# A change to a kernel

A Trainium2 kernel in Tile for eight cores. Each change is traced through the code before it is run; then its result is given, and at the end why.

## The inputs

From the reference program:

~~~python
kernel_name = 'mk_adaln_d1_jaxref_r4_15fa87'
_drawn_inputs = setup_float32
def setup_float32(seed: int=0):
    np.random.seed(seed)
    _w = jnp.asarray
    def _L0_attn_setup():
        import jax, jax.numpy as jnp
        import numpy as np
        import math
        B, L, D, H = (32, 128, 1024, 32)
        HD = D // H
        key = jax.random.key(0)
        ks = jax.random.split(key, 9)
        s = 1.0 / math.sqrt(D)
        return {'x': jax.random.normal(ks[0], (B, L, D), jnp.float32), 'Wq': jax.random.normal(ks[1], (D, D), jnp.float32) * s, 'bq': jax.random.normal(ks[2], (D,), jnp.float32) * s, 'Wk': jax.random.normal(ks[3], (D, D), jnp.float32) * s, 'bk': jax.random.normal(ks[4], (D,), jnp.float32) * s, 'Wv': jax.random.normal(ks[5], (D, D), jnp.float32) * s, 'bv': jax.random.normal(ks[6], (D,), jnp.float32) * s, 'Wo': jax.random.normal(ks[7], (D, D), jnp.float32) * s, 'bo': jax.random.normal(ks[8], (D,), jnp.float32) * s}
    _L0_attn_in = _L0_attn_setup()
    def _L0_ffn_setup():
        import jax, jax.numpy as jnp
        import numpy as np
        LORA_SCALE = 16.0 / jnp.sqrt(16.0)
        TOP_K = 2
        key = jax.random.key(0)
        k1, k2, k3, k4 = jax.random.split(key, 4)
        B_, S, D, O, E, R = (4, 512, 1024, 1024, 4, 16)
        x = jax.random.normal(k1, (B_, S, D), dtype=jnp.float32)
        router_w = jax.random.normal(k2, (E, D), dtype=jnp.float32) * 0.02
        A = jax.random.normal(k3, (E, R, D), dtype=jnp.float32) * 0.02
        B = jax.random.normal(k4, (O,), dtype=jnp.float32)
        B = jax.random.normal(k4, (E, O, R), dtype=jnp.float32) * 0.02
        return {'x': x, 'router_w': router_w, 'A': A, 'B': B}
    _L0_ffn_in = _L0_ffn_setup()
    _L0_c = _w((lambda *s: np.random.randn(*s).astype(np.float32) * 0.05)(4, 1024))
    _L0_wmod = _w((lambda *s: np.random.randn(*s).astype(np.float32) * 0.05)(1024, 6 * 1024) * 1024 ** (-0.5))
    _d = {'L0_attn_x': _L0_attn_in['x'], 'L0_attn_Wq': _L0_attn_in['Wq'], 'L0_attn_bq': _L0_attn_in['bq'], 'L0_attn_Wk': _L0_attn_in['Wk'], 'L0_attn_bk': _L0_attn_in['bk'], 'L0_attn_Wv': _L0_attn_in['Wv'], 'L0_attn_bv': _L0_attn_in['bv'], 'L0_attn_Wo': _L0_attn_in['Wo'], 'L0_attn_bo': _L0_attn_in['bo'], 'L0_ffn_router_w': _L0_ffn_in['router_w'], 'L0_ffn_A': _L0_ffn_in['A'], 'L0_ffn_B': _L0_ffn_in['B'], 'L0_c': _L0_c, 'L0_wmod': _L0_wmod}
    _x0 = _d['L0_attn_x']
    _d['L0_attn_x'] = jax.random.normal(jax.random.fold_in(jax.random.key(0), 1), (4, 1024, 1024), dtype=_x0.dtype)
    del _x0
    return _d
def setup_float32(seed=0):
    import zlib
    import numpy as np
    out = dict(_drawn_inputs(seed))
    spreads = {}
    factors = {'L0_attn_bq': 61.738, 'L0_attn_bk': 64.0, 'L0_attn_bv': 6.779, 'L0_attn_bo': 7.477}
    for name, (base, spread) in spreads.items():
        noise = np.random.default_rng([zlib.crc32(name.encode()), seed]).standard_normal(out[name].shape)
        drawn = base * np.exp(spread * noise) if base else spread * noise
        out[name] = jnp.asarray(drawn.astype(out[name].dtype))
    for name, factor in factors.items():
        out[name] = (out[name] * factor).astype(out[name].dtype)
    return out
def setup_inputs():
    return {k: jnp.asarray(v).astype(jnp.bfloat16) for k, v in setup_float32(0).items()}
~~~

## The kernel

This version passes the check below.

~~~python
import concourse.bass as bass
from concourse import mybir
from concourse.masks import make_identity
A = mybir.AluOpType
AF = mybir.ActivationFunctionType
BF = mybir.dt.bfloat16
F32 = mybir.dt.float32
G8 = [list(range(8))]
def input_shard_spec():
    return {}
NC = 4
LORA_SCALE = 4.0
EPS = 1e-5
def kernel(tc, ins, outs):
    nc = tc.nc
    V, S, G, T, SY = nc.vector, nc.scalar, nc.gpsimd, nc.tensor, nc.sync
    x_in = ins["L0_attn_x"]
    out = outs[0]
    pid_s = SY.partition_id()
    half_s = SY.snap(pid_s % 2)
    batch_s = SY.snap(pid_s // 2)
    slot_s = SY.snap((pid_s // 2) * 2)
    pid_v = V.partition_id()
    slot_v = V.snap((pid_v // 2) * 2)
    half_v = V.snap((pid_v % 2) * 128)
    batch_v = V.snap(pid_v // 2)
    from contextlib import ExitStack
    with ExitStack() as st:
        E = st.enter_context
        const = E(tc.sbuf_pool(name="const", bufs=1))
        keep = E(tc.sbuf_pool(name="keep", bufs=1))
        work = E(tc.sbuf_pool(name="work", bufs=2))
        ppool = E(tc.sbuf_pool(name="ppool", bufs=5))
        small = E(tc.sbuf_pool(name="small", bufs=4))
        dram = E(tc.tile_pool(name="dram", bufs=1, space=bass.MemoryType.DRAM))
        psS = E(tc.psum_pool(name="psS", bufs=2))
        psA = E(tc.psum_pool(name="psA", bufs=2))
        psM = E(tc.psum_pool(name="psM", bufs=2))
        woT = keep.tile([128, 8, 8, 128], BF, name="woT")
        modall = const.tile([128, 8, 24], F32, name="modall")
        at_recv = {}
        for c in range(NC):
            for g in range(4):
                if c < NC - 1:
                    at_recv[c, g] = dram.tile([8, 128, 256], BF, name=f"atr{c}{g}")
                else:
                    at_recv[c, g] = keep.tile([128, 8, 256], BF, name=f"atr{c}{g}")
        o_recv = [dram.tile([8, 128, 1024], BF, name="or0")]
        o_recv += [keep.tile([128, 8, 1024], BF, name=f"or{c}") for c in (1, 2)]
        or3 = keep.tile([128, 2, 8, 512], BF, name="or3")
        shared = [modall[:], woT[:]] + [at_recv[c, g][:] for c in range(NC) for g in range(4)]
        shared += [o[:] for o in o_recv] + [or3[:, 0], or3[:, 1]]
        cc = E(tc.collective(replica_groups=G8, shared_outs=shared, sems=2 + 4 * NC + NC + 1))
        sem_mod = cc.sems[0]
        sem_at = {(c, g): cc.sems[1 + c * 4 + g] for c in range(NC) for g in range(4)}
        sem_wo = cc.sems[-1]
        sem_o = [cc.sems[1 + 4 * NC + c] for c in range(NC + 1)]
        E(tc.manual_schedule())
        S.preload_act_table_set("natural_log_exp_and_others")
        ident = const.tile([128, 128], BF, name="ident")
        make_identity(nc, ident[:])
        ones = const.tile([128, 128], BF, name="ones")
        V.memset(ones[:], 1.0)
        eps = const.tile([128, 1], F32, name="eps")
        V.memset(eps[:], EPS)
        c32 = const.tile([32, 128], BF, name="c32")
        SY.dma_start(out=c32[:], in_=ins["L0_c"].rearrange("b (k p) -> (b k) p", p=128))
        or1f = o_recv[1][:].rearrange("p a b -> p (a b)")
        or2f = o_recv[2][:].rearrange("p a b -> p (a b)")
        or3f = or3[:].rearrange("p n a b -> p (n a b)")
        wmod = or2f[:, 0:6144].rearrange("p (k n) -> p k n", k=8)
        ar_raw = or2f[0:68, 6144:7168]
        b_raw = or2f[:, 7168:7680].rearrange("p (o e r) -> p o e r", o=8, e=4)
        wraw = {"q": or1f[:, 0:4096], "k": or1f[:, 4096:8192], "v": or3f[:, 0:4096]}
        wraw = {nm: w.rearrange("p (m d) -> p m d", m=4) for nm, w in wraw.items()}
        wo_raw = or3f[:, 4096:5120]
        dg = or3f[:, 5120:6144].rearrange("p (o c) -> p o c", o=8)
        sbB = or3f[:, 6144:7168].rearrange("p (o c) -> p o c", o=8)
        xt = {}
        def load_x(c):
            xt[c] = work.tile([128, 2, 1024], BF, name="xt")
            SY.dma_start(out=xt[c][:], in_=x_in[bass.ds(batch_s, 1), c * 256:(c + 1) * 256, :].rearrange("o (t p) d -> p (o t) d", p=128))
        def load_w(nm):
            SY.dma_start(out=wraw[nm], in_=ins[f"L0_attn_W{nm}"][bass.ds(half_s * 512, 512), :].rearrange("(m p) d -> p m d", p=128))
        load_w("q")
        brow = const.tile([4, 128], BF, name="brow")
        SY.dma_start(out=brow[:], in_=ins["L0_attn_bq"][bass.ds(half_s * 512, 512)].rearrange("(k p) -> k p", p=128))
        bvrow = const.tile([1, 512], BF, name="bvrow")
        SY.dma_start(out=bvrow[:], in_=ins["L0_attn_bv"][bass.ds(half_s * 512, 512)][None, :])
        wmod_v = ins["L0_wmod"].rearrange("(k p) n -> p k n", p=128)
        for h in range(2):
            SY.dma_start(out=wmod[:, 4 * h:4 * h + 4], in_=wmod_v[:, 4 * h:4 * h + 4, bass.ds(pid_s * 768, 768)])
        load_x(0)
        wT = {nm: keep.tile([128, 8, 512], BF, name=f"w{nm}T") for nm in ("q", "k", "v")}
        ev = [0]
        def evac(dst, src):
            ev[0] += 1
            if ev[0] % 2:
                S.activation(dst, src, AF.Copy)
            else:
                V.tensor_copy(dst, src)
        def w_transpose(nm):
            for kk in range(2):
                p = psS.tile([128, 4, 512], BF, name="s", tag="s")
                for k4 in range(4):
                    for m in range(4):
                        T.transpose(p[:, k4, m * 128:(m + 1) * 128],
                                    wraw[nm][:, m, (kk * 4 + k4) * 128:(kk * 4 + k4 + 1) * 128], ident[:])
                for hh in range(2):
                    evac(wT[nm][:, kk * 4 + hh * 2:kk * 4 + hh * 2 + 2, :], p[:, hh * 2:hh * 2 + 2, :])
        pt = psM.tile([128, 512], BF, name="m", tag="m")
        cs = const.tile([32, 128], BF, name="cs")
        ce = const.tile([32, 128], F32, name="ce")
        S.activation(ce[:], c32[:], AF.Exp, scale=-1.0)
        V.tensor_scalar(ce[:], ce[:], 1.0, None, op0=A.add)
        V.reciprocal(ce[:], ce[:])
        V.tensor_tensor(cs[:], ce[:], c32[:], op=A.mult)
        T.transpose(pt[:, 0:32], cs[:], ident[0:32, 0:32])
        T.transpose(pt[:, 32:36], brow[:], ident[0:4, 0:4])
        sT = const.tile([128, 4, 8], BF, name="sT")
        V.tensor_copy(sT[:], pt[:, 0:32].rearrange("p (b k) -> p b k", b=4))
        bqT = const.tile([128, 4], F32, name="bqT")
        V.tensor_copy(bqT[:], pt[:, 32:36])
        bvB = const.tile([128, 512], F32, name="bvB")
        pb = psM.tile([128, 512], F32, name="m", tag="m")
        T.matmul(pb[:], lhsT=ones[0:1, :], rhs=bvrow[:], start=True, stop=True)
        V.tensor_copy(bvB[:], pb[:])
        w_transpose("q")
        pm = psM.tile([128, 6, 4], F32, name="m", tag="m")
        for j in range(6):
            for k in range(8):
                T.matmul(pm[:, j, :], lhsT=wmod[:, k, j * 128:(j + 1) * 128], rhs=sT[:, :, k],
                         start=(k == 0), stop=(k == 7))
        mods = const.tile([128, 24], F32, name="mods")
        V.tensor_copy(mods[:], pm[:].rearrange("p j b -> p (j b)"))
        inc = cc.remote_dma_broadcast_einops(modall[:], mods[:], remote_sem=sem_mod, repeat="R p c -> S p R c")
        cc.wait_inc(sem_mod, inc, acquire=[modall[:]])
        for nm in ("k", "v"):
            V.tensor_copy(wraw[nm][0:1, 0, 0:1], mods[0:1, 0:1])
            load_w(nm)
        borow = const.tile([1, 1024], BF, name="borow")
        def load_rest():
            SY.dma_start(out=wo_raw, in_=ins["L0_attn_Wo"][bass.ds(pid_s * 128, 128), :])
            SY.dma_start(out=borow[:], in_=ins["L0_attn_bo"][None, :])
            SY.dma_start(out=ar_raw[0:64], in_=ins["L0_ffn_A"].rearrange("e r d -> (e r) d"))
            SY.dma_start(out=ar_raw[64:68], in_=ins["L0_ffn_router_w"][:, :])
            for e in range(4):
                SY.dma_start(out=b_raw[:, :, e, :], in_=ins["L0_ffn_B"][e].rearrange("(o p) r -> p o r", p=128))
        load_x(1)
        xn = {}
        def layernorm(c):
            xn[c] = xt[c]
            mv = small.tile([128, 2, 2], F32, name="mv")
            rs = small.tile([128, 2], F32, name="rs")
            for t in range(2):
                stt = small.tile([128, 2, 6], F32, name="stt")
                for i in range(2):
                    V.bn_stats(stt[:, i, :], xt[c][:, t, i * 512:(i + 1) * 512])
                    yield 400
                V.bn_aggr(mv[:, t], stt[:])
            S.activation(rs[:], mv[:, :, 1], AF.Ln, bias=eps[:])
            S.activation(rs[:], rs[:], AF.Exp, scale=-0.5)
            yield 300
            for t in range(2):
                V.tensor_scalar(xn[c][:, t, :], xt[c][:, t, :], mv[:, t, 0:1], rs[:, t:t + 1], op0=A.subtract, op1=A.mult)
        for _ in layernorm(0):
            pass
        w_transpose("k")
        mrt = const.tile([128, 48], F32, name="mrt")
        mr = mrt[:]
        V.tensor_copy(mr.rearrange("p (r j) -> p r j", r=8).unsqueeze(1),
                      modall[:].rearrange("p r (j b) -> p b r j", b=4)[:, bass.ds(batch_v, 1)])
        sa, sb = mr[:, 0:8], mr[:, 24:32]
        ca1 = const.tile([128, 8], F32, name="ca1")
        V.tensor_scalar(ca1[:], mr[:, 8:16], 1.0, None, op0=A.add)
        hT = {}
        def make_hT(c):
            hT[c] = work.tile([128, 8, 256], BF, name="hT")
            for q in range(2):
                p = psM.tile([128, 4, 256], BF, name="m", tag="m")
                for k4 in range(4):
                    k = q * 4 + k4
                    for t in range(2):
                        T.transpose(p[:, k4, t * 128:(t + 1) * 128], xn[c][:, t, k * 128:(k + 1) * 128], ident[:])
                for k4 in range(4):
                    k = q * 4 + k4
                    V.tensor_scalar(hT[c][:, k, :], p[:, k4, :], ca1[:, k:k + 1], sa[:, k:k + 1], op0=A.mult, op1=A.add)
                yield 550
        qT = keep.tile([128, 4, 1024], BF, name="qT")
        kT = keep.tile([128, 4, 1024], BF, name="kT")
        v_sb = keep.tile([128, 8, 512], BF, name="v_sb")
        def proj_qk(c, m):
            cs_ = slice(c * 256, (c + 1) * 256)
            p = psM.tile([128, 2, 256], F32, name="m", tag="m")
            for i, nm in enumerate(("q", "k")):
                for k in range(8):
                    T.matmul(p[:, i, :], lhsT=wT[nm][:, k, m * 128:(m + 1) * 128], rhs=hT[c][:, k, :],
                             start=(k == 0), stop=(k == 7))
                    if k % 4 == 3:
                        yield 450
            V.tensor_scalar(qT[:, m, cs_], p[:, 0, :], bqT[:, m:m + 1], None, op0=A.add)
            V.tensor_copy(kT[:, m, cs_], p[:, 1, :])
        def proj_v(c, t):
            p = psM.tile([128, 512], F32, name="m", tag="m")
            for k in range(8):
                T.matmul(p[:], lhsT=hT[c][:, k, t * 128:(t + 1) * 128], rhs=wT["v"][:, k, :],
                         start=(k == 0), stop=(k == 7))
                if k % 2 == 1:
                    yield 450
            V.tensor_tensor(v_sb[:, c * 2 + t, :], p[:], bvB[:], op=A.add)
        scale = 32 ** -0.5
        fillers = []
        def fill(ns, until=None):
            while fillers and (until is not None or ns > 0):
                key, gen = fillers[0]
                try:
                    ns -= next(gen)
                except StopIteration:
                    fillers.pop(0)
                    if until is not None and key == until:
                        return
            return ns
        done = set()
        def need(key):
            if any(k == key for k, _ in fillers):
                fill(0, until=key)
        later = []
        def after(n, fn):
            later.append([n, fn])
        def tick():
            for item in list(later):
                item[0] -= 1
                if item[0] <= 0:
                    later.remove(item)
                    item[1]()
        accs = {}
        prev = [None]
        credit = [0]
        def av(c, g, i, ps_):
            if i == 0:
                accs[c, g] = psA.tile([128, 2, 256], F32, name="acc", tag="a")
            acc = accs[c, g]
            last = i == c
            if last:
                need(("v", c, 1))
            for kk in range(2):
                kb = 2 * i + kk
                if last and kk == 1:
                    pc, qs = slice(256, 384), slice(128, 256)
                else:
                    pc, qs = slice(kk * 256, kk * 256 + 256), slice(0, 256)
                for what in range(2):
                    for h in range(4):
                        lhs = v_sb[:, kb, g * 128 + h * 32:g * 128 + h * 32 + 32] if what == 0 else ones[:, 0:32]
                        T.matmul(acc[h * 32:h * 32 + 32, what, qs], lhsT=lhs, rhs=ps_[h // 2][:, h % 2, pc],
                                 start=(kb == 0 and what == 0), stop=(last and kk == 1), skip_group_check=True,
                                 tile_position=(0, h * 32))
            if last:
                after(1, lambda: normalize(c, g, acc))
        def normalize(c, g, acc):
            rl = work.tile([128, 256], F32, name="rl")
            S.activation(rl[:], acc[:, 1, :], AF.Ln)
            S.activation(rl[:], rl[:], AF.Exp, scale=-1.0)
            on = work.tile([128, 256], BF, name="on", bufs=3)
            V.tensor_tensor(on[:], acc[:, 0, :], rl[:], op=A.mult)
            def send():
                dst = at_recv[c, g]
                pat = "R p q -> S R p q" if c < NC - 1 else "R p q -> S p R q"
                n = cc.remote_dma_broadcast_einops(dst[:], on[:], remote_sem=sem_at[c, g], repeat=pat)
                cc.wait_inc(sem_at[c, g], n, acquire=[dst[:]])
            after(1, send)
        def period(c, g, i, rate, wide):
            if i == 0:
                need(("qk", c, g))
            q0 = c * 256
            sps = [psS.tile([128, 2, 512], F32, name="s", tag="s") for _ in range(2)]
            pts = [ppool.tile([128, 2, 512], BF, name="pt") for _ in range(2)]
            def s_mm(kk, h):
                kb = 2 * i + kk
                if i == c and kk == 1:
                    so, qs = slice(256, 384), slice(q0 + 128, q0 + 256)
                else:
                    so, qs = slice(kk * 256, kk * 256 + 256), slice(q0, q0 + 256)
                r = h * 32
                T.matmul(sps[h // 2][:, h % 2, so], lhsT=kT[r:r + 32, g, kb * 128:(kb + 1) * 128],
                         rhs=qT[r:r + 32, g, qs], start=True, stop=True, tile_position=(r, 0))
            def soft(hp):
                w = 512 if i < c else 384
                S.activation(pts[hp][:, :, 0:w], sps[hp][:, :, 0:w], AF.Exp, scale=scale)
                if i == c:
                    dv = pts[hp][:].rearrange("p h (b q) -> p h b q", b=2)[:, :, :, 0:128]
                    G.affine_select(out=dv, in_=dv, pattern=[[0, 2], [0, 2], [1, 128]], compare_op=A.is_ge,
                                    fill=0.0, base=0, channel_multiplier=-1)
            if wide:
                for kk in range(2):
                    for h in range(4):
                        s_mm(kk, h)
                soft(0)
                soft(1)
                tick()
                credit[0] = fill(credit[0] + rate) or 0
            else:
                for hp in range(2):
                    for kk in range(2):
                        for hh in range(2):
                            s_mm(kk, hp * 2 + hh)
                    soft(hp)
                    if hp == 0:
                        credit[0] = fill(credit[0] + rate) or 0
                tick()
            if prev[0] is not None:
                av(*prev[0])
            prev[0] = (c, g, i, pts)
        def attention(c, rate, wide):
            for g in range(4):
                for i in range(c + 1):
                    period(c, g, i, rate, wide)
        def run(*gens):
            for g_ in gens:
                for _ in g_:
                    pass
        def pre(c):
            yield from layernorm(c)
            yield from make_hT(c)
            if c + 2 < NC:
                load_x(c + 2)
        def add_qkv(c):
            fillers.append((("hT", c), pre(c)))
            fillers.append((("qk", c, 0), proj_qk(c, 0)))
            for t in range(2):
                fillers.append((("v", c, t), proj_v(c, t)))
            for m in range(1, 4):
                fillers.append((("qk", c, m), proj_qk(c, m)))
        cb1 = const.tile([128, 8], F32, name="cb1")
        gates = {}
        def make_gates():
            V.tensor_scalar(cb1[:], mr[:, 32:40], 1.0, None, op0=A.add)
            for nm, off, fac in (("a", 16, 1.0), ("b", 40, LORA_SCALE)):
                sg = const.tile([128, 8], F32, name=f"sg{nm}")
                ab = const.tile([128, 8], F32, name=f"ab{nm}")
                gv = mr[:, off:off + 8]
                V.tensor_scalar(sg[:], gv, 0.0, 2.0, op0=A.is_ge, op1=A.mult)
                V.tensor_scalar(sg[:], sg[:], -1.0, fac, op0=A.add, op1=A.mult)
                V.scalar_tensor_tensor(ab[:], gv, -1.0, gv, op0=A.mult, op1=A.max)
                V.scalar_tensor_tensor(ab[:], ab[:], 0.25, sg[:], op0=A.max, op1=A.mult)
                gates[nm] = ab
        gaB = const.tile([128, 1024], BF, name="gaB")
        def wo_share():
            p = psM.tile([128, 8, 128], BF, name="m", tag="m")
            for k in range(8):
                T.transpose(p[:, k, :], wo_raw[:, k * 128:(k + 1) * 128], ident[:])
            wo_mine = const.tile([128, 8, 128], BF, name="wo_mine")
            V.tensor_copy(wo_mine[:], p[:])
            n = cc.remote_dma_broadcast_einops(woT[:], wo_mine[:], remote_sem=sem_wo, repeat="R p k o -> S p R k o")
            cc.wait_inc(sem_wo, n, acquire=[woT[:]])
            yield 560
        def wo_scale():
            make_gates()
            yield 300
            for o in range(8):
                V.tensor_scalar(dg[:, o, :], ident[:], gates["a"][:, o:o + 1], None, op0=A.mult)
            for i in range(2):
                p = psM.tile([128, 512], F32, name="m", tag="m")
                for o in range(4):
                    T.matmul(p[:, o * 128:(o + 1) * 128], lhsT=ones[:], rhs=dg[:, i * 4 + o, :], start=True, stop=True)
                V.tensor_copy(gaB[:, i * 512:(i + 1) * 512], p[:])
            V.tensor_tensor(bo_b[:], borow[:], gaB[0:1, :], op=A.mult)
            yield 600
            for o in range(8):
                V.tensor_tensor(woT[:, o], woT[:, o],
                                gaB[:, o * 128:(o + 1) * 128].unsqueeze(1).to_broadcast([128, 8, 128]), op=A.mult)
                yield 300
        bo_b = const.tile([1, 1024], BF, name="bo_b")
        aT = const.tile([128, 8, 68], BF, name="aT")
        aTs = const.tile([128, 8, 68], BF, name="aTs")
        biasM = const.tile([128, 68], F32, name="biasM")
        bTs = const.tile([64, 1024], BF, name="bTs")
        def prep_ffn():
            p = psM.tile([128, 8, 68], BF, name="m", tag="m")
            for k in range(8):
                T.transpose(p[:, k, :], ar_raw[:, k * 128:(k + 1) * 128], ident[0:68, 0:68])
            V.tensor_copy(aT[:], p[:])
            for k in range(8):
                V.tensor_scalar(aTs[:, k, :], aT[:, k, :], cb1[:, k:k + 1], None, op0=A.mult)
                V.tensor_scalar(sbB[:, k, :], ones[:], sb[:, k:k + 1], None, op0=A.mult)
                yield 150
            p = psM.tile([128, 68], F32, name="m", tag="m")
            for k in range(8):
                T.matmul(p[:], lhsT=sbB[:, k, :], rhs=aT[:, k, :], start=(k == 0), stop=(k == 7))
            V.tensor_copy(biasM[:], p[:])
            bv_ = b_raw.rearrange("p o e r -> p o (e r)")
            for o in range(8):
                V.tensor_scalar(bv_[:, o, :], bv_[:, o, :], gates["b"][:, o:o + 1], None, op0=A.mult)
            yield 300
            p = psM.tile([64, 1024], BF, name="m", tag="m")
            for o in range(8):
                T.transpose(p[:, o * 128:(o + 1) * 128], bv_[:, o, :], ident[:])
            V.tensor_copy(bTs[:], p[:])
            yield 2000
        iota = const.tile([128, 4], F32, name="iota")
        for e in range(4):
            V.memset(iota[:, e:e + 1], float(e))
        l8s = []
        for i in range(2):
            l8 = const.tile([128, 8], F32, name=f"l8{i}")
            V.memset(l8[:], -3.0e38)
            l8s.append(l8)
        def post(c):
            if c < NC - 1:
                at = work.tile([128, 2, 4, 128], BF, name="at")
                for g in range(4):
                    SY.dma_start(out=at[:, :, g, :],
                                 in_=at_recv[c, g][bass.ds(slot_s, 2), :, bass.ds(half_s * 128, 128)].rearrange("r p q -> p r q"))
            else:
                at = work.tile([128, 2, 4, 128], BF, name="at")
                for g in range(4):
                    V.tensor_copy(at[:, :, g, :], at_recv[c, g][:, bass.ds(slot_v, 2), bass.ds(half_v, 128)])
            xo = work.tile([128, 1024], BF, name="xo")
            SY.dma_start(out=xo[:], in_=x_in.rearrange("b (c h p) d -> c b h p d", c=NC, h=2)[c][bass.ds(batch_s, 1), bass.ds(half_s, 1)].rearrange("a b p d -> p (a b d)"))
            yield 800
            x1 = work.tile([128, 1024], F32, name="x1", bufs=1)
            stt = small.tile([128, 2, 6], F32, name="stt")
            for n in range(2):
                p = psM.tile([128, 512], F32, name="m", tag="m")
                T.matmul(p[:], lhsT=ones[0:1, :], rhs=bo_b[:, n * 512:(n + 1) * 512], start=True, stop=False)
                for i, (g, j) in enumerate([(g, j) for g in range(4) for j in range(2)]):
                    T.matmul(p[:], lhsT=at[:, j, g, :], rhs=woT[:, n * 4:n * 4 + 4, j * 4 + g, :],
                             start=False, stop=(i == 7))
                    if i % 2 == 1:
                        yield 430
                V.tensor_tensor(x1[:, n * 512:(n + 1) * 512], p[:], xo[:, n * 512:(n + 1) * 512], op=A.add)
                V.bn_stats(stt[:, n, :], x1[:, n * 512:(n + 1) * 512])
            mv = small.tile([128, 2], F32, name="mv")
            V.bn_aggr(mv[:], stt[:])
            yield 500
            rs = small.tile([128, 1], F32, name="rs1")
            S.activation(rs[:], mv[:, 1:2], AF.Ln, bias=eps[:])
            S.activation(rs[:], rs[:], AF.Exp, scale=-0.5)
            x2 = work.tile([128, 1024], BF, name="x2", bufs=1)
            V.tensor_scalar(x2[:], x1[:], mv[:, 0:1], rs[:], op0=A.subtract, op1=A.mult)
            yield 800
            p = psM.tile([128, 8, 128], BF, name="m", tag="m")
            for k in range(8):
                T.transpose(p[:, k, :], x2[:, k * 128:(k + 1) * 128], ident[:])
            h2T = work.tile([128, 8, 128], BF, name="h2T", bufs=1)
            V.tensor_copy(h2T[:], p[:])
            yield 600
            p = psM.tile([128, 68], F32, name="m", tag="m")
            for k in range(8):
                T.matmul(p[:], lhsT=h2T[:, k, :], rhs=aTs[:, k, :], start=(k == 0), stop=(k == 7))
            yield 300
            mid = small.tile([128, 64], F32, name="mid")
            l8 = l8s[c % 2]
            V.tensor_tensor(l8[:, 0:4], p[:, 64:68], biasM[:, 64:68], op=A.add)
            V.tensor_tensor(mid[:], p[:, 0:64], biasM[:, 0:64], op=A.add)
            mx = small.tile([128, 8], F32, name="mx")
            ix = small.tile([128, 8], mybir.dt.uint32, name="ix")
            V.max(mx[:], l8[:])
            V.max_index(ix[:], mx[:], l8[:])
            ixf = small.tile([128, 2], F32, name="ixf")
            V.tensor_copy(ixf[:], ix[:, 0:2])
            nm = small.tile([128, 1], F32, name="nm")
            V.tensor_scalar(nm[:], mx[:, 0:1], -1.0, None, op0=A.mult)
            yield 500
            ex = small.tile([128, 4], F32, name="ex")
            S.activation(ex[:], l8[:, 0:4], AF.Exp, bias=nm[:])
            k1 = small.tile([128, 4], F32, name="k1")
            V.tensor_scalar(k1[:], iota[:], ixf[:, 0:1], None, op0=A.is_equal)
            V.scalar_tensor_tensor(k1[:], iota[:], ixf[:, 1:2], k1[:], op0=A.is_equal, op1=A.add)
            gs = small.tile([128, 1], F32, name="gs")
            V.tensor_tensor(k1[:], k1[:], ex[:], op=A.mult)
            V.reduce_sum(gs[:], k1[:], axis=mybir.AxisListType.X)
            V.reciprocal(gs[:], gs[:])
            V.tensor_scalar(k1[:], k1[:], gs[:], None, op0=A.mult)
            gm = small.tile([128, 4, 16], BF, name="gm")
            V.tensor_tensor(gm[:], mid[:].rearrange("p (e r) -> p e r", e=4), k1[:].unsqueeze(2).to_broadcast([128, 4, 16]), op=A.mult)
            yield 700
            p = psM.tile([64, 128], BF, name="m", tag="m")
            T.transpose(p[:], gm[:].rearrange("p e r -> p (e r)"), ident[:])
            gmT = small.tile([64, 128], BF, name="gmT")
            V.tensor_copy(gmT[:], p[:])
            yield 300
            ot = work.tile([128, 1024], BF, name="ot", bufs=1)
            for n in range(2):
                p = psM.tile([128, 512], F32, name="m", tag="m")
                T.matmul(p[:], lhsT=gmT[:], rhs=bTs[:, n * 512:(n + 1) * 512], start=True, stop=True)
                V.tensor_tensor(ot[:, n * 512:(n + 1) * 512], p[:], x1[:, n * 512:(n + 1) * 512], op=A.add)
            yield 500
            ov = out.rearrange("b (c h p) d -> c b h p d", c=NC, h=2)[c]
            if c < NC - 1:
                dst = o_recv[c]
                pat = "R p q -> S R p q" if c < 1 else "R p q -> S p R q"
                n = cc.remote_dma_broadcast_einops(dst[:], ot[:], remote_sem=sem_o[c], repeat=pat)
                cc.wait_inc(sem_o[c], n, acquire=[dst[:]])
                after(4, lambda: store(c, ov, dst))
            else:
                for n in range(2):
                    dst = or3[:, n]
                    k = cc.remote_dma_broadcast_einops(dst, ot[:, n * 512:(n + 1) * 512], remote_sem=sem_o[c + n],
                                                       repeat="R p q -> S p R q")
                    cc.wait_inc(sem_o[c + n], k, acquire=[dst])
                    for i in range(4):
                        SY.dma_start(out=ov[i, :, :, n * 512:(n + 1) * 512].rearrange("h p d -> p h d"),
                                     in_=dst[:, 2 * i:2 * i + 2, :])
        def store(c, ov, dst):
                if c < 1:
                    SY.dma_start(out=ov, in_=dst[:].rearrange("(b h) p d -> b h p d", h=2))
                else:
                    for i in range(4):
                        SY.dma_start(out=ov[i].rearrange("h p d -> p h d"), in_=dst[:, 2 * i:2 * i + 2, :])
        for _ in make_hT(0):
            pass
        run(proj_qk(0, 0))
        w_transpose("v")
        run(proj_v(0, 0), proj_v(0, 1))
        load_x(2)
        load_rest()
        for m in range(1, 4):
            fillers.append((("qk", 0, m), proj_qk(0, m)))
        for c in range(1, NC):
            add_qkv(c)
            if c == 1:
                fillers.append((("wo",), wo_share()))
            if c == 2:
                fillers += [(("wos",), wo_scale()), (("ffn",), prep_ffn()), (("post", 0), post(0))]
        attention(0, 2500, True)
        attention(1, 2000, True)
        attention(2, 1700, True)
        fillers += [(("post", c), post(c)) for c in (1, 2)]
        attention(3, 1300, False)
        av(*prev[0])
        for _ in range(3):
            tick()
        need(("post", 2))
        while later:
            tick()
        run(post(3))
        while later:
            tick()
~~~

## The check

Each version is built for the chip and then run in the instruction-level simulator with its race detector on. The run must end, and the outputs must be finite and agree with the reference within bounds. A version can fail by a data race, a semaphore race, a deadlock, NaN or inf, wrong values, a read of memory that it has not written, or a refusal by the build. The simulator fills memory that was never written with NaN and refuses most reads of bytes that still belong to an earlier tile. Tile gives a tile its slot at its first write; tiles of one tag take their slots in the order in which the code first writes them, while other ready work may be reordered; a deadlock over slots is found when the kernel is built.

## Change 1, to the kernel above

~~~diff
--- before.py
+++ after.py
@@ -156,11 +156,11 @@
                 stt = small.tile([128, 2, 6], F32, name="stt")
                 for i in range(2):
                     V.bn_stats(stt[:, i, :], xt[c][:, t, i * 512:(i + 1) * 512])
-                    yield 400
                 V.bn_aggr(mv[:, t], stt[:])
+                yield 0
             S.activation(rs[:], mv[:, :, 1], AF.Ln, bias=eps[:])
             S.activation(rs[:], rs[:], AF.Exp, scale=-0.5)
-            yield 300
+            yield 0
             for t in range(2):
                 V.tensor_scalar(xn[c][:, t, :], xt[c][:, t, :], mv[:, t, 0:1], rs[:, t:t + 1], op0=A.subtract, op1=A.mult)
         for _ in layernorm(0):
@@ -233,6 +233,16 @@
                 if item[0] <= 0:
                     later.remove(item)
                     item[1]()
+        sides = []
+        starts = {}
+        def side_step():
+            ns = 0
+            for gen in list(sides):
+                try:
+                    ns += next(gen)
+                except StopIteration:
+                    sides.remove(gen)
+            return ns
         accs = {}
         prev = [None]
         credit = [0]
@@ -298,7 +308,7 @@
                 soft(0)
                 soft(1)
                 tick()
-                credit[0] = fill(credit[0] + rate) or 0
+                credit[0] = fill(credit[0] + rate - side_step()) or 0
             else:
                 for hp in range(2):
                     for kk in range(2):
@@ -306,7 +316,7 @@
                             s_mm(kk, hp * 2 + hh)
                     soft(hp)
                     if hp == 0:
-                        credit[0] = fill(credit[0] + rate) or 0
+                        credit[0] = fill(credit[0] + rate - side_step()) or 0
                 tick()
             if prev[0] is not None:
                 av(*prev[0])
@@ -314,16 +324,21 @@
         def attention(c, rate, wide):
             for g in range(4):
                 for i in range(c + 1):
+                    sides.extend(starts.get((c, g * (c + 1) + i), ()))
                     period(c, g, i, rate, wide)
         def run(*gens):
             for g_ in gens:
                 for _ in g_:
                     pass
+        norms = {}
         def pre(c):
-            yield from layernorm(c)
+            for _ in norms[c]:
+                pass
             yield from make_hT(c)
-            if c + 2 < NC:
+            if c + 2 < NC and c > 0:
                 load_x(c + 2)
+                norms[c + 2] = layernorm(c + 2)
+                sides.append(norms[c + 2])
         def add_qkv(c):
             fillers.append((("hT", c), pre(c)))
             fillers.append((("qk", c, 0), proj_qk(c, 0)))
@@ -356,9 +371,10 @@
             yield 560
         def wo_scale():
             make_gates()
-            yield 300
+            yield 0
             for o in range(8):
                 V.tensor_scalar(dg[:, o, :], ident[:], gates["a"][:, o:o + 1], None, op0=A.mult)
+            yield 0
             for i in range(2):
                 p = psM.tile([128, 512], F32, name="m", tag="m")
                 for o in range(4):
@@ -369,7 +385,8 @@
             for o in range(8):
                 V.tensor_tensor(woT[:, o], woT[:, o],
                                 gaB[:, o * 128:(o + 1) * 128].unsqueeze(1).to_broadcast([128, 8, 128]), op=A.mult)
-                yield 300
+                if o % 2:
+                    yield 0
         bo_b = const.tile([1, 1024], BF, name="bo_b")
         aT = const.tile([128, 8, 68], BF, name="aT")
         aTs = const.tile([128, 8, 68], BF, name="aTs")
@@ -380,23 +397,26 @@
             for k in range(8):
                 T.transpose(p[:, k, :], ar_raw[:, k * 128:(k + 1) * 128], ident[0:68, 0:68])
             V.tensor_copy(aT[:], p[:])
+            yield 700
             for k in range(8):
                 V.tensor_scalar(aTs[:, k, :], aT[:, k, :], cb1[:, k:k + 1], None, op0=A.mult)
                 V.tensor_scalar(sbB[:, k, :], ones[:], sb[:, k:k + 1], None, op0=A.mult)
-                yield 150
+                if k % 4 == 3:
+                    yield 0
             p = psM.tile([128, 68], F32, name="m", tag="m")
             for k in range(8):
                 T.matmul(p[:], lhsT=sbB[:, k, :], rhs=aT[:, k, :], start=(k == 0), stop=(k == 7))
             V.tensor_copy(biasM[:], p[:])
+            yield 300
             bv_ = b_raw.rearrange("p o e r -> p o (e r)")
             for o in range(8):
                 V.tensor_scalar(bv_[:, o, :], bv_[:, o, :], gates["b"][:, o:o + 1], None, op0=A.mult)
-            yield 300
+            yield 0
             p = psM.tile([64, 1024], BF, name="m", tag="m")
             for o in range(8):
                 T.transpose(p[:, o * 128:(o + 1) * 128], bv_[:, o, :], ident[:])
             V.tensor_copy(bTs[:], p[:])
-            yield 2000
+            yield 700
         iota = const.tile([128, 4], F32, name="iota")
         for e in range(4):
             V.memset(iota[:, e:e + 1], float(e))
@@ -405,20 +425,24 @@
             l8 = const.tile([128, 8], F32, name=f"l8{i}")
             V.memset(l8[:], -3.0e38)
             l8s.append(l8)
+        xo = {}
+        def load_xo(c):
+            xo[c] = work.tile([128, 1024], BF, name="xo")
+            SY.dma_start(out=xo[c][:], in_=x_in.rearrange("b (c h p) d -> c b h p d", c=NC, h=2)[c][bass.ds(batch_s, 1), bass.ds(half_s, 1)].rearrange("a b p d -> p (a b d)"))
         def post(c):
+            at = work.tile([128, 2, 4, 128], BF, name="at")
             if c < NC - 1:
-                at = work.tile([128, 2, 4, 128], BF, name="at")
                 for g in range(4):
                     SY.dma_start(out=at[:, :, g, :],
                                  in_=at_recv[c, g][bass.ds(slot_s, 2), :, bass.ds(half_s * 128, 128)].rearrange("r p q -> p r q"))
             else:
-                at = work.tile([128, 2, 4, 128], BF, name="at")
                 for g in range(4):
                     V.tensor_copy(at[:, :, g, :], at_recv[c, g][:, bass.ds(slot_v, 2), bass.ds(half_v, 128)])
-            xo = work.tile([128, 1024], BF, name="xo")
-            SY.dma_start(out=xo[:], in_=x_in.rearrange("b (c h p) d -> c b h p d", c=NC, h=2)[c][bass.ds(batch_s, 1), bass.ds(half_s, 1)].rearrange("a b p d -> p (a b d)"))
-            yield 800
-            x1 = work.tile([128, 1024], F32, name="x1", bufs=1)
+            if c + 1 < NC:
+                load_xo(c + 1)
+            yield 0
+            yield 0
+            x1 = work.tile([128, 1024], F32, name="x1")
             stt = small.tile([128, 2, 6], F32, name="stt")
             for n in range(2):
                 p = psM.tile([128, 512], F32, name="m", tag="m")
@@ -426,13 +450,11 @@
                 for i, (g, j) in enumerate([(g, j) for g in range(4) for j in range(2)]):
                     T.matmul(p[:], lhsT=at[:, j, g, :], rhs=woT[:, n * 4:n * 4 + 4, j * 4 + g, :],
                              start=False, stop=(i == 7))
-                    if i % 2 == 1:
-                        yield 430
-                V.tensor_tensor(x1[:, n * 512:(n + 1) * 512], p[:], xo[:, n * 512:(n + 1) * 512], op=A.add)
+                V.tensor_tensor(x1[:, n * 512:(n + 1) * 512], p[:], xo[c][:, n * 512:(n + 1) * 512], op=A.add)
                 V.bn_stats(stt[:, n, :], x1[:, n * 512:(n + 1) * 512])
+                yield 2300
             mv = small.tile([128, 2], F32, name="mv")
             V.bn_aggr(mv[:], stt[:])
-            yield 500
             rs = small.tile([128, 1], F32, name="rs1")
             S.activation(rs[:], mv[:, 1:2], AF.Ln, bias=eps[:])
             S.activation(rs[:], rs[:], AF.Exp, scale=-0.5)
@@ -510,29 +532,34 @@
                         SY.dma_start(out=ov[i].rearrange("h p d -> p h d"), in_=dst[:, 2 * i:2 * i + 2, :])
         for _ in make_hT(0):
             pass
+        load_x(2)
         run(proj_qk(0, 0))
         w_transpose("v")
-        run(proj_v(0, 0), proj_v(0, 1))
-        load_x(2)
+        norms[1] = layernorm(1)
+        run(proj_v(0, 0), norms[1], proj_v(0, 1))
+        norms[2] = layernorm(2)
         load_rest()
+        load_xo(0)
         for m in range(1, 4):
             fillers.append((("qk", 0, m), proj_qk(0, m)))
         for c in range(1, NC):
             add_qkv(c)
-            if c == 1:
-                fillers.append((("wo",), wo_share()))
-            if c == 2:
-                fillers += [(("wos",), wo_scale()), (("ffn",), prep_ffn()), (("post", 0), post(0))]
-        attention(0, 2500, True)
-        attention(1, 2000, True)
-        attention(2, 1700, True)
-        fillers += [(("post", c), post(c)) for c in (1, 2)]
-        attention(3, 1300, False)
+        starts[0, 1] = [norms[2]]
+        starts[0, 2] = [wo_share()]
+        starts[1, 1] = [wo_scale()]
+        starts[1, 3] = [prep_ffn()]
+        starts[2, 0] = [post(0)]
+        starts[2, 6] = [post(1)]
+        starts[3, 4] = [post(2)]
+        attention(0, 3500, True)
+        attention(1, 2300, True)
+        attention(2, 2000, True)
+        attention(3, 1500, False)
         av(*prev[0])
         for _ in range(3):
             tick()
-        need(("post", 2))
-        while later:
+        while sides:
+            side_step()
             tick()
         run(post(3))
         while later:
~~~

### Trace

1. The hunks in order.
 - `layernorm`: yields moved. Touches `mv`, `stt`, `rs`, `xt`.
 - `sides`, `starts`, `side_step` are new; both `fill` calls subtract `side_step()`. Touches whatever the generators touch, tag "m" included.
 - `attention` extends `sides` at (c, g*(c+1)+i).
 - `pre` drains `norms[c]`; for c=1 it loads x(3).
 - `wo_scale`, `prep_ffn`: yields moved. Touches `dg`, `sbB`, `ar_raw`, `b_raw`, tag "m".
 - `load_xo` prefetches `xo`; `post` gets new yields; `x1` goes from 1 to 2 buffers.
 - Main: `load_x(2)` earlier, `norms[1]`, `norms[2]`, `load_xo(0)`, `starts`, final `while sides`.

2. Does a generator run twice, or before its names exist? `norms[1]` is exhausted by `run`; `pre(1)` then loops over nothing. `norms[2]` is created before `attention(0)` and joins `sides` at (0,1). `pre(2)` may drain it first, and the next `side_step` meets StopIteration and removes it. `norms[3]` is made by `pre(1)`, which is ahead of `pre(3)` in the FIFO `fillers`. `side_step()` is evaluated before `fill`, so no generator is re-entered. `xo` in `post` is never assigned locally, so it is the outer dict.

3. `xt` has two slots. `load_x(2)` follows `make_hT(0)`, the last reader of `xt[0]`; `load_x(3)` follows `make_hT(1)`, the last reader of `xt[1]`. The sync queue's wait for those transposes needs only x, ident and modulation, all loaded earlier on it. No cycle.

4. Side schedule, one step per period. `wo_share` runs at (0,2), after `load_rest`. `wo_scale` starts at (1,1): gates (1,1), `dg` (1,2), `gaB`/`bo_b` (1,3), `woT` in pairs at (1,4) to (1,7). `prep_ffn` starts at (1,3): `aT` (1,3), `aTs`/`sbB` (1,4),(1,5), `biasM` (1,6), `b_raw` scale (1,7), `bTs` at overall step 5, which is (2,0). `cb1` and `gates["b"]` come from `make_gates` at (1,1). `post(0)` starts at (2,0), and its first matmul is its third step, (2,2). Every weight is written by then: `woT` by (1,7), `bTs` by (2,0), before its use at (2,10).

5. Is `at_recv` read before the line that sends and waits for it? `av(0,3,0)` is called at the end of (1,0); `normalize` fires at the tick of (1,1), `send` with `wait_inc` at (1,2). `post(0)` reads at (2,0). For c=1: av at the end of (2,0), send at (2,2), read at (2,6). For c=2: av at the end of (3,0), normalize (3,1), send (3,2), read at index 4 of attention 3. For c=3: av after the loop, then three ticks, with the send on the second; `post(3)` follows. All reads come after their acquire.

6. Tag "m" has two banks. How many are live at once? A filler `proj_qk` or `proj_v` holds one over its yields. `wo_scale` and `prep_ffn` evacuate within each step. `post` evacuates within a step except around `yield 300` after the router matmul: seventh step allocates, eighth reads. For `post(0)` these are (2,6) and (2,7); `post(1)` is then at its first two steps, which use no PSUM, and its own first matmul is at (2,8). `post(1)` holds over (3,0) to (3,1); `post(2)` starts at (3,4) and holds over (3,10) to (3,11). So at most one filler and one side tile are live.

7. Can that pair still block? In (2,6) the filler may finish its tile and start another while the router tile waits for vector reads issued at (2,7). The new tile takes the filler's own freed bank, whose evacuation is already issued; slots are taken from a free pool. The two live tiles lie in different banks, so a filler's open accumulation is not cleared by a side's `start=True`: the Trainium skill's PSUM page limits that clearing to the bank written.

8. Other slots. `x1`: `post(0)` from (2,2) to (2,10), `post(1)` from (2,8) to (3,4), `post(2)` from (3,6). Two suffice. `x2`, `h2T` and `ot` have one each, and post uses are at least six steps apart: `ot` of `post(0)` is sent at (2,11), that of `post(1)` written at (3,4). `xo`: xo2 is loaded at (2,6) over xo0, last read (2,3); xo3 at (3,4) over xo1, last read (2,9). `mv` and `stt` have four slots and at most a few overlapping users. `l8s[c % 2]` separates neighbours.

9. Space grows by 4096 bytes. Roughly: keep 131072, work 42496, ppool 10240, const about 19200, small about 4096: about 207100 against about 208 KiB usable by the SBUF page. That leaves over 5.5 KiB. PSUM is unchanged at 4+2+2 banks.

10. Remote writes over staging. `o_recv[2]` holds `ar_raw` and `b_raw`, and any core's `post(2)` may write it. That core first needs every core's at[2,g]. On each core the transposes that read `b_raw` are issued on the tensor queue at (2,0), before the av matmuls of c=2 whose results feed `on` and the send. The tensor engine page states that matmuls complete in program order, so the reads precede the send. `or1` staging was consumed by the weight transposes, which feed all attention. `or3` (`wraw["v"]`, `dg`, `sbB`, `wo_raw`) is sent to only at the end of a core's `post(3)`, later still. `woT` has no local access before its receive, and scaling follows `wait_inc`.

11. Sync queue order across cores: `store(0)` comes four ticks after (2,11), at (3,3), before the `post(2)` loads at (3,4). It waits for all cores' `post(0)`, none of which needs a later sync DMA. `post(2)` ends at (3,15); `while sides` then finds little or nothing, and `later` drains the stores, so every output block is written.

12. Weighing: no step shows a fault. The riskiest new access is the router tile held over a `fill` in a two-bank tag, closed by the one-filler, one-side count and the spare bank already evacuated. The next is remote overwriting of `b_raw`, closed by its read at (2,0) ahead of the c=2 sends. The forecast is a pass, with some risk left in slot handling.

Verdict before the run: it passes the check (chance of passing: 82 in 100).

### Result

The version passed the check.

## Why change 1 passed

A near version deadlocked:

~~~text
concourse.bass_interp.DeadlockException: Deadlock detected!
Tile x1_1826 (needed by I-1838, InstTensorTensor from kernel.py::453) is waiting for a slot of tag 'x1' (without tag= or offset=, a tile's tag is its name) of pool 'work' (bufs=1); all of that tag's slots are held by x1_1500.
Tile m_1870 (needed by I-1871, InstMatmult from kernel.py::501) is waiting for a slot of tag 'm' (without tag= or offset=, a tile's tag is its name) of pool 'psM' (bufs=2); all of that tag's slots are held by m_1766, m_1828.
If the tiles on a line above must be live at the same time, raise bufs= for their tag or give some of them another tag.
[cut]
~~~

From that version to this one:

~~~diff
--- before.py
+++ after.py
@@ -443,5 +443,5 @@
             yield 0
             yield 0
-            x1 = work.tile([128, 1024], F32, name="x1", bufs=1)
+            x1 = work.tile([128, 1024], F32, name="x1")
             stt = small.tile([128, 2, 6], F32, name="stt")
             for n in range(2):
~~~

The place most likely to break is `x1` in `post`. Each period advances every side generator by one step. `post(0)` starts at (2,0): it writes `x1` from its third step, (2,2), and reads it last in its eleventh, (2,10). `post(1)` starts at (2,6) and first writes its own `x1` at (2,8). Two tiles are therefore live from (2,8) to (2,10), and `x1 = work.tile([128, 1024], F32, name="x1")` takes the pool's two slots. `post(2)` writes from (3,6), after `post(1)`'s last read at (3,4).

With `bufs=1` the build stopped. The message says x1_1826 waits for the slot of x1_1500, and m_1870 for slots of m_1766 and m_1828. Counting lines on from the `x1` add at 453, line 501 is `T.transpose(p[:], gm[:]...)`: `post(0)` at (2,9), on the way to its last `x1` read. m_1828 is likely `post(1)`'s projection tile, drained only by the blocked add; m_1766 is likely an open filler tile, whose vector evacuation the code issues after that add. So the new `x1` waits for the old one's release, which waits for a last read that the vector engine issues only behind the blocked add, since `manual_schedule` keeps the written order; on its way that read also waits for a bank that the new one's producer holds. The rule, from the message, is that tiles live together need separate slots. The original ran its posts one after another, `post(0)` to `post(2)` from `fillers`, so one `x1` sufficed there.

The trace in hindsight. Step 8 decided it: "post(0) from (2,2) to (2,10), post(1) from (2,8) to (3,4), post(2) from (3,6)" recounts exactly and gives two live tiles. Two slips. Step 3 has ident and the modulation loaded on the sync queue, but `make_identity` builds the first and the broadcast into `modall` brings the second; its conclusion stands. Step 4 puts `bTs` "at overall step 5"; it is `prep_ffn`'s sixth step, though (2,0) is right. Step 12 ranked the router tile in tag "m" as riskiest; the near version shows the `x1` overlap was the tighter place. Step 9's total recounts to about 207100 bytes of about 208 KiB. The pass settles the doubts on slots, space and store order for the build and the simulator; the remote overwrite of `b_raw` on a chip is not run.

To carry over. When stages that ran one after another are started as interleaved generators, list first write and last read by period for every one-buffer tile, and check whether under `manual_schedule` the newer tile's first write is written ahead of the older tile's last read on the same engine, or the newer tile's producer holds banks that the older tile's last reader still needs.
